# A change to a kernel

A Trainium2 kernel in raw Bass. Each change is traced through the code before it is run; then its result is given, and at the end why.

## The inputs

From the reference program:

~~~python
kernel_name = 'mk_adj_resnorm_d4_adj_r2_1fc909'
~~~

The reference program's inputs, by name, type and shape:

~~~text
x: float32 [4096, 256]
adj: float32 [4096, 4096]
L1_gnn_W: float32 [256, 256]
L2_gnn_W1: float32 [256, 128]
L2_gnn_W2: float32 [128, 128]
L2_gnn_W3: float32 [128, 64]
L2_gnn_W4: float32 [64, 128]
L2_gnn_W5: float32 [128, 128]
L2_gnn_W6: float32 [128, 256]
L3_gnn_W: float32 [256, 256]
L3_gnn_b: float32 [256]
~~~

## The kernel

This version passes the check below. Parts that the changes do not touch are left out, as marked.

~~~python
from contextlib import ExitStack
import concourse.bass as bass
from concourse import mybir
ALU = mybir.AluOpType
ACT = mybir.ActivationFunctionType
AX = mybir.AxisListType
F32 = mybir.dt.float32
F16 = mybir.dt.float16
BF16 = mybir.dt.bfloat16
I32 = mybir.dt.int32
P = 128
LN_EPS = 1e-5
# ... lines 13 to 15 left out
TOP = 2.0 ** 14
TINY = 2.0 ** -100
EXPONENT = 0x7F800000
SLOTS = 4
KEPT = 3
GK = 8
MOB, G1, G2, G3, G4, G5, G6, NORM = range(8)
NAMES = ["mob", "g1", "g2", "g3", "g4", "g5", "g6", "norm"]
class Chain:
    def __init__(self, eng, sem, base=0):
        self.eng, self.sem, self.base, self.n = eng, sem, base, 0
    def __call__(self, ins):
        ins.then_inc(self.sem, 1)
        self.n += 1
        self.eng.wait_ge(self.sem, self.base + self.n)
def build(nc, x, adj, w_mob, w1, w2, w3, w4, w5, w6, w_norm_t, b_rows, out):
    N, D = x.shape
    T = N // P
    K = N // P
    NG = K // GK
    GROUPS = T // SLOTS
    H = w1.shape[1]
    H2 = w3.shape[1]
    WZ = D + 2
    WIDTH = {MOB: D, G1: H, G2: H, G3: H2, G4: H2, G5: H, G6: H, NORM: D}
    CHUNKS = T // 4
    ctx = ExitStack()
    with ctx:
        def sb(name, shape, dt=F32):
            return ctx.enter_context(nc.sbuf_tensor(name, shape, dt))
        made = {}
        def sem(name):
            if name not in made:
                made[name] = ctx.enter_context(nc.semaphore(name))
# ... lines 50 to 72 stand in the diff
                "z_turned": (G4,), "zT_ready": (G4,),
# ... lines 74 to 81 stand in the diff
        Z = sb("Z", [P, T, WZ])
        ZP = sb("ZP", [P, T * 2 * WZ], F16)
        TILE = K * 2 * P
# ... lines 85 to 88 left out
        PAIR = arena[:, 7 * N:9 * N].rearrange("p (g k h i) -> p g k h i", g=NG, k=GK, h=2)
        MASK = arena[:, 9 * N:10 * N].rearrange("p (g k i) -> p g k i", g=NG, k=GK)
# ... lines 91 to 99 stand in the diff
        w1_sb = sb("w1_sb", [P, D // P, H])
        w2_sb = sb("w2_sb", [P, H])
        w3_sb = sb("w3_sb", [P, H2])
        w4_sb = sb("w4_sb", [H2, H])
        w5_sb = sb("w5_sb", [P, H])
        w6_sb = sb("w6_sb", [P, D])
        wnorm_sb = sb("wnorm_sb", [P, D // P, D])
        b_sb = sb("b_sb", [P, D])
# ... lines 108 to 116 left out
        row_inv = sb("row_inv", [P, T])
        row_sum = sb("row_sum", [P, T])
# ... lines 119 to 125 stand in the diff
        norm_bound = sb("norm_bound", [P, T])
        z_max = sb("z_max", [P, 1])
        x_max = sb("x_max", [P, 4])
# ... lines 129 to 134 stand in the diff
        bt = sb("bt", [P, 10, T])
        gt = sb("gt", [P, 24, SLOTS])
        y4 = sb("y4", [P, SLOTS, D])
        xs4 = sb("xs4", [P, SLOTS, D])
        y = y4[:, 0, :]
        xs = xs4[:, 0, :]
        half = y4[:, 1, 0:H]
        r = y4[:, 2, 0:H]
        z4 = y4[:, 3, 0:H]
        xd = y4[:, 3, :]
        yb = y4[:, 1, :]
        yc = y4[:, 2, :]
# ... lines 147 to 153 left out
        TURNED = [[bank[:, 3 * u + c, :].bitcast(F16) for c in range(3)] for u in range(2)]
        x_rows = x.rearrange("(t p) f -> p t f", p=P)
        adj_rows = adj.rearrange("(t p) n -> t p n", p=P)
# ... lines 157 to 163 stand in the diff
            def load_rows(t, b, g):
                sp.dma_start(RAW[:, b, g * GK * P:(g + 1) * GK * P],
# ... lines 166 to 168 left out
            for c in range(4):
                part = slice(c * T // 4, (c + 1) * T // 4)
                sp.dma_start(X[:, part, :], x_rows[:, part, :]).then_inc(sem(f"x_in{c}"), 16)
# ... lines 172 to 178 left out
                sp.dma_start(dst, src).then_inc(sem("weights_in"), 16)
# ... lines 180 to 199 left out
            sp.wait_ge(sem("group_used"), NG * T)
            for g in range(NG):
                sp.wait_ge(sem(f"pairs_stored{g}"), 16 * T)
            def load_half(stage, t, s, half):
                a, z = streamed(stage, half)
                sp.dma_start(RING[:, s % 2, a - KEPT:z - KEPT, :, :].rearrange("p k h i -> p (k h i)"),
                             pairs_dram[t, :, a * 2 * P:z * 2 * P]).then_inc(sem(f"ring_in{s % 2}{half}"), 16)
            def load_kept(c):
                tiles = slice(c * T // 4, (c + 1) * T // 4)
                sp.dma_start(STAY[:, tiles, :, :, :].rearrange("p t k h i -> p t (k h i)"),
                             pairs_dram[tiles, :, 0:KEPT * 2 * P].rearrange("t p f -> p t f")).then_inc(
# ... lines 211 to 221 stand in the diff
                        for half in range(2):
                            used = ("half_used", "agg_done")[half]
                            if not (isinstance(g, int) and s < 2):
                                sp.wait_ge(*at(used, stage, t - 1))
                            elif stage > 0:
                                sp.wait_ge(*at(used, stage - 1, T - 1 + s))
                            load_half(stage, t, s, half)
                        if stage == MOB and isinstance(g, int) and s == 1:
# ... lines 230 to 244 stand in the diff
            zp0 = zp_view("inc")
            def turn_group(n, g):
                pe.wait_ge(sem("rows_split"), n + 1)
                if not (isinstance(n, int) and n < 2):
                    pe.wait_ge(sem("pairs_done"), n - 1)
                    pe.wait_ge(sem("mask_done"), n - 1)
                for c in range(3):
                    for kk in range(GK):
                        mm = pe.transpose(TURNED[g % 2][c][:, kk * P:(kk + 1) * P],
                                          ROWS[:, c, (g * GK + kk) * P:(g * GK + kk + 1) * P], ident16[:, :])
                mm.then_inc(sem("turned"), 1)
            def multiply_group(t, g):
# ... lines 257 to 259 left out
                if g == 0 and not (isinstance(t, int) and t == 0):
                    pe.wait_ge(*at("acc_read", "inc", t))
                for kk in range(GK):
# ... lines 263 to 266 left out
                    def mm(side, lhs, rhs, start=False, stop=False):
# ... lines 268 to 275 left out
            def turn_x(stage, t, src, b):
                pe.wait_ge(*at("acc_read" if stage == NORM else "xs_ready", stage, t + 1))
                pe.wait_ge(*at("xT_ready", stage, t))
                for c in range(D // P):
                    mm = turn(b[:, c * P:(c + 1) * P], src[:, c * P:(c + 1) * P])
                mm.then_inc(sem("xs_turned"), 1)
            def product_x(stage, t, src, w, width, b):
                pe.wait_ge(*at("xT_ready", stage, t + 1))
                pe.wait_ge(*at("prod_read", stage, t))
                for c in range(D // P):
                    mm = pe.matmul(b[:, 0:width], src[:, c * P:(c + 1) * P], w[:, c, :],
                                   start=c == 0, stop=c == D // P - 1)
                mm.then_inc(sem("prod_ready"), 1)
            def pair_of_tiles(i):
                for b in range(2):
                    t = 2 * i + b
                    for g in range(NG):
# ... lines 293 to 298 left out
                        if g == 1:
                            turn_x("inc", t - 1, xs, bank[:, 7, 0:D])
                        if g == 2:
                            product_x("inc", t - 1, xT, wmob_sb, D, bank[:, 7, D:2 * D])
# ... lines 303 to 309 stand in the diff
                pair_of_tiles(i)
            pair_of_tiles(T // 2 - 1)
            turn_x("inc", T - 1, xs, bank[:, 7, 0:D])
            product_x("inc", T - 1, xT, wmob_sb, D, bank[:, 7, D:2 * D])
            def small_turn(stage, t, w):
                pe.wait_ge(*at("acc_read", stage, t + 1))
                pe.wait_ge(*at("rT_ready", stage, t))
                pe.sem_inc(sem("pe_marks"), 1)
                turn(bank[0:w, 6, 0:P], r[:, 0:w]).then_inc(sem("r_turned"), 1)
            def small_product(stage, t, w, weights, wo):
                pe.wait_ge(*at("rT_ready", stage, t + 1))
                pe.wait_ge(*at("small_read", stage, t))
                pe.matmul(bank[:, 7, 0:wo], xT[0:w, 0:P], weights, start=True, stop=True).then_inc(
                    sem("small_ready"), 1)
# ... lines 324 to 331 left out
                    sem("prod_ready"), 1)
            def after(stage, t):
                if stage in (G1, G2):
                    weights, wo = (w2_sb[:, :], H) if stage == G1 else (w3_sb[:, :], H2)
                    return [(8, lambda: small_turn(stage, t, H)),
                            (16, lambda: small_product(stage, t, H, weights, wo))]
                if stage == G4:
                    return [(6, lambda: small_turn(stage, t, H2)),
                            (13, lambda: small_product(stage, t, H2, w4_sb[:, :], H)),
                            (20, lambda: turn_z4(stage, t)), (27, lambda: product_z4(stage, t))]
                if stage == G6:
                    return [(8, lambda: small_turn(stage, t, H)),
                            (16, lambda: small_product(stage, t, H, w6_sb[:, :], D))]
                if stage == NORM:
                    return [(8, lambda: turn_x(stage, t, yb, bank[:, 4, :])),
                            (16, lambda: product_x(stage, t, zT, wnorm_sb, D, bank[:, 5, :]))]
                return []
            def after_group(g):
                steps = []
                for s in range(SLOTS):
                    t = SLOTS * g + s
# ... lines 353 to 359 stand in the diff
                if stage == MOB:
                    acc = bank[:, s, 0:D + 1]
                    if not isinstance(g, int):
# ... lines 363 to 389 stand in the diff
                        n = D + 1 if stage == MOB else D
                        pe.matmul(acc[:, 0:n], high, zp[:, k, 0, 0:n], start=a, stop=False)
                        pe.matmul(acc[:, 0:n], high, zp[:, k, 1, 0:n], start=False, stop=False)
                        mm = pe.matmul(acc[:, 0:n], low, zp[:, k, 0, 0:n], start=False, stop=z)
                    else:
                        pe.matmul(acc[:, 0:2 * w], high, zp[:, k, :, :].rearrange("p h f -> p (h f)"),
                                  start=a, stop=False, skip_group_check=True)
                        mm = pe.matmul(acc[:, w:2 * w], low, zp[:, k, 0, :], start=False, stop=z,
# ... lines 398 to 421 stand in the diff
                                    base=0, pattern=[[-1, P]], channel_multiplier=1).then_inc(sem("ident_ready"), 1)
            pool.wait_ge(sem("ident_ready"), 2)
            nc.gpsimd.tensor_copy(ident16[:, :], ident[:, :]).then_inc(sem("ident_ready"), 1)
            with pool.Fori(0, T) as t:
                pool.wait_ge(*at("xs_ready", "inc", t + 1))
                nc.gpsimd.tensor_copy(X[:, t, :], xs).then_inc(sem("x_kept"), 1)
            with pool.Fori(0, GROUPS) as g:
                pool.wait_ge(*at("xs_ready", MOB, SLOTS * g + SLOTS))
                nc.gpsimd.tensor_copy(X[:, bass.ds(SLOTS * g, SLOTS), :], xs4[:, :, :]).then_inc(
                    sem("x_kept"), 1)
            with pool.Fori(0, T) as t:
                pool.wait_ge(*at("rows_ready", G6, t + 1))
                nc.gpsimd.tensor_copy(X[:, t, :], xs).then_inc(sem("x_kept"), 1)
        @block.scalar
        def _(act):
            def A(*args, **kw):
                return nc.scalar.activation(*args, **kw)
            def A_at(*args, **kw):
                act.sem_inc(sem("act_marks"), 1)
                return A(*args, **kw)
            def split_high(stage, src):
                zp = zp_view(stage)
                w = zp.shape[3]
                act.wait_ge(*at("z_scale_ready", stage, 1))
                for c in range(CHUNKS):
                    A(zp[:, 4 * c:4 * c + 4, 0, :], src[:, 4 * c:4 * c + 4, 0:w], ACT.Copy,
                      scale=z_scale[:, 0:1]).then_inc(sem("z_high_done"), 1)
# ... lines 449 to 454 left out
            def high_rows(t, b, g):
                act.wait_ge(sem("row_scale_ready"), t + 1)
                if not (isinstance(t, int) and t == 0):
                    act.wait_ge(sem("turned"), NG * t + g + 1 - NG)
                A_at(ROWS[:, 0, g * GK * P:(g + 1) * GK * P], RAW[:, b, g * GK * P:(g + 1) * GK * P], ACT.Copy,
                     scale=row_scale[:, bass.ds(t, 1)], accum_out=sum_parts[:, t, g:g + 1]).then_inc(
                         sem("high_rows_done"), 1)
            def copy_mask(n, g):
                act.wait_ge(sem("turned"), n + 1)
# ... lines 464 to 483 left out
                A_at(Z[:, t, 0:D], bank[:, 7, D:2 * D], ACT.Copy).then_inc(sem("prod_read"), 1)
# ... lines 485 to 531 left out
            zp = zp_view(MOB)
# ... lines 533 to 537 left out
            with act.Fori(0, GROUPS) as g:
                act.wait_ge(sem("mob_in1"), g + 1)
# ... lines 540 to 565 left out
                for s in range(SLOTS):
                    keep_xT(MOB, SLOTS * g + s, xT, bank[:, 6, :])
            def keep_half(stage, t, b):
# ... lines 569 to 582 stand in the diff
                        keep_half(stage, t, b)
                        if stage in (G1, G2):
# ... lines 585 to 587 left out
                        if stage == G4:
                            act.wait_ge(*at("z_turned", stage, t + 1))
                            act.wait_ge(*at("prod_ready", stage, t))
# ... lines 591 to 597 stand in the diff
                    keep_xT(NORM, t, zT, bank[:, 4, :])
                    root_var(NORM, t)
                    act.wait_ge(*at("rows_ready", NORM, t + 1))
                    act.dma_start(out_rows[t], xs4[:, b, :]).then_inc(sem(f"out_done{b}"), 16)
            for b in range(2):
                act.wait_ge(sem(f"out_done{b}"), 16 * (T // 2))
# ... lines 604 to 615 stand in the diff
                V.tensor_scalar(z_pair[:, 0:1], z_top[:, 3:4], TOP, None, ALU.mult)
# ... lines 617 to 626 stand in the diff
                for c in range(CHUNKS):
                    for_c = slice(4 * c, 4 * c + 4)
                    dve.wait_ge(*at("z_high_done", stage, c + 1))
                    V.scalar_tensor_tensor(zp[:, for_c, 1, :], src[:, for_c, 0:w], z_scale[:, 0:1],
                                           zp[:, for_c, 0, :], ALU.mult, ALU.subtract).then_inc(
                                               sem("z_low_done"), 1)
# ... lines 633 to 636 left out
            def norm_ready(stage, link, src):
                mean_var(link, src)
                V.tensor_scalar(stat[:, 0:1], mv[:, 0, 1:2], LN_EPS, None, ALU.add).then_inc(sem("var_ready"), 1)
            def norm_rows(stage, link, t, dst, src, ready):
                dve.wait_ge(*at("dev_ready", stage, t + 1))
                link(V.reciprocal(stat[:, 2:3], stat[:, 1:2]))
                V.tensor_scalar(dst, src, mv[:, 0, 0:1], stat[:, 2:3], ALU.subtract, ALU.mult).then_inc(
                    sem(ready), 1)
# ... lines 645 to 661 left out
                    dve.wait_ge(sem("turned"), n + 1 - NG)
# ... lines 663 to 667 left out
                dve.wait_ge(sem("turned"), n + 1)
# ... lines 669 to 691 left out
            def read_sums(t):
# ... lines 693 to 695 left out
                V.scalar_tensor_tensor(y, bank[:, 6, D:2 * D], stat[:, 13:14], yb, ALU.mult, ALU.add).then_inc(
                    sem("acc_read"), 1)
                dve.wait_ge(*at("acc_read", "inc", t + 1))
                norm_ready("inc", link, y)
            def finish_rows(t):
                if not (isinstance(t, int) and t == 0):
                    dve.wait_ge(*at("xs_turned", "inc", t))
                    dve.wait_ge(sem("x_squared"), t)
                    dve.wait_ge(*at("x_kept", "inc", t))
                norm_rows("inc", Chain(dve, sem("dve_read"), READ * t + READ - 1), t, xs, y, "xs_ready")
# ... lines 706 to 708 left out
            for c in range(4):
                dve.wait_ge(sem(f"x_in{c}"), 16)
                part = slice(c * T // 4, (c + 1) * T // 4)
# ... lines 712 to 718 stand in the diff
            scale_of_rows(1)
# ... lines 720 to 774 left out
            V.tensor_tensor(bt[:, 0, :], bt[:, 5, :], bt[:, 6, :], ALU.mult).then_inc(sem("factor_in3"), 1)
# ... lines 776 to 787 left out
            link(magnitude(bt[:, 5, :], bt[:, 4, :]))
            link(magnitude(bt[:, 3, :], gamma1[:, :]))
# ... lines 790 to 812 stand in the diff
                                   ALU.subtract)
            with dve.Fori(0, T) as t:
                dve.wait_ge(*at("z_high_done", MOB, t + 2))
# ... lines 816 to 822 stand in the diff
                link = Chain(dve, sem("dve_mob"), MOB_STEPS * g)
                rows = bass.ds(SLOTS * g, SLOTS)
                for s in range(SLOTS):
                    t = SLOTS * g + s
# ... lines 827 to 840 stand in the diff
                V.tensor_scalar(row(3), row(1), 1.0, None, ALU.mult).then_inc(sem("mob_in2"), 1)
# ... lines 842 to 847 left out
                artanh_in(link, row(10), row(18), row(9), row(16), row(17)).then_inc(sem("mob_in3"), 1)
                dve.wait_ge(sem("mob_out3"), g + 1)
                artanh_out(link, row(19), row(11), row(10), row(18), row(9), row(16), row(17))
                V.tensor_tensor(row(10), row(19), row_sum[:, rows], ALU.mult).then_inc(sem("mob_in4"), 1)
# ... lines 852 to 876 left out
                V.tensor_scalar(row(13), mv[:, :, 1], LN_EPS, None, ALU.add).then_inc(sem("mob_in8"), 1)
                dve.wait_ge(sem("mob_out9"), g + 1)
                link(V.reciprocal(row(15), row(14)))
                dve.wait_ge(*at("xs_turned", MOB, SLOTS * g))
                dve.wait_ge(*at("x_kept", MOB, g))
                for s in range(SLOTS):
                    V.tensor_scalar(xs4[:, s, :], y4[:, s, :], mv[:, s, 0:1], gt[:, 15, s:s + 1], ALU.subtract,
                                    ALU.mult).then_inc(sem("xs_ready"), 1)
# ... lines 885 to 950 stand in the diff
                    norm_ready(NORM, link, y)
                    if not isinstance(i, int):
# ... lines 953 to 960 left out
def kernel(**inputs):
# ... lines 962 to 969 left out
    args = [nc.dram_tensor(f"in_{n}", a.shape, mybir.dt.from_np(a.dtype), kind="ExternalInput").ap()
# ... lines 971 to 975 left out
~~~

## The check

Each version is built for the chip and then run in the instruction-level simulator with its race detector on. The run must end, and the outputs must be finite and agree with the reference within bounds. A version can fail by a data race, a semaphore race, a deadlock, NaN or inf, wrong values, a read of memory that it has not written, or a refusal by the build. The simulator fills memory that was never written with NaN and refuses most reads of bytes that still belong to an earlier tile.

## Change 1, to the kernel above

~~~diff
--- before.py
+++ after.py
@@ -50,23 +50,27 @@
             return made[name]
         def total(name, stage):
             turning = ("inc", MOB, NORM)
-            if name in ("z_max_ready", "z_max_turned", "z_pair_ready", "z_pair_sent", "z_scale_ready"):
+            if name in ("z_max_ready", "z_max_turned"):
+                return 0 if stage == G1 else 1
+            if name in ("z_pair_ready", "z_pair_sent", "z_scale_ready"):
                 return 1
             if name == "z_high_done":
-                return T + 1 if stage == MOB else CHUNKS
+                return {"inc": CHUNKS, MOB: T + 1}.get(stage, 0)
             if name == "z_low_done":
-                return T if stage == MOB else CHUNKS
+                return {"inc": CHUNKS, MOB: T}.get(stage, 0)
+            if name == "z_split":
+                return 0 if stage in ("inc", MOB) else T
             if name == "x_kept" and stage == MOB:
                 return GROUPS
             if name == "dve_scales":
-                return 0 if stage in ("inc", MOB) else 5
+                return {"inc": 0, MOB: 0, G1: 4}.get(stage, 5)
             if name == "dve_conv":
-                return {G3: T, G5: T, G6: 3 * T}.get(stage, 0)
+                return CONV_STEPS.get(stage, 0) * T
             given = {
                 "acc_read": ("inc", *range(8)), "agg_done": tuple(range(8)), "half_used": tuple(range(8)),
                 "xs_ready": ("inc", MOB), "rows_ready": (G6, NORM),
                 "xT_ready": turning, "xs_turned": turning, "x_kept": ("inc", MOB, G6),
-                "prod_ready": (*turning, G4), "prod_read": (*turning, G3, G4, G5, G6),
+                "prod_ready": (*turning, G4), "prod_read": (*turning, G3, G4, G5),
                 "var_ready": ("inc", G6, NORM), "dev_ready": ("inc", G6, NORM),
                 "half_ready": (G1, G2, G3, G4, G5, G6), "rT_ready": (G1, G2, G4, G6),
                 "r_turned": (G1, G2, G4, G6), "small_ready": (G1, G2, G4, G6), "small_read": (G1, G2, G4, G6),
@@ -74,8 +78,10 @@
             }[name]
             return T if stage in given else 0
         def at(name, stage, value):
-            before = ["inc", *range(8)]
+            early = name[:2] == "z_" and name != "z_split" or name == "dve_scales"
+            before = ["inc", MOB, G1, NORM, G2, G3, G4, G5, G6] if early else ["inc", *range(8)]
             return sem(name), sum(total(name, s) for s in before[:before.index(stage)]) + value
+        CONV_STEPS = {G1: 1, G2: 1, G3: 2, G4: 1, G5: 2, G6: 4}
         pairs_dram = nc.dram_tensor("adj_pairs", [T, P, K * 2 * P], F16, kind="Internal").ap()
         bank = ctx.enter_context(nc.psum_tensor("bank", [P, 8, 512], F32))
         X = sb("X", [P, T, D])
@@ -91,9 +97,11 @@
         STAY = arena[:, 0:T * KEPT * 2 * P].rearrange("p (t k h i) -> p t k h i", k=KEPT, h=2, i=P)
         RING = arena[:, T * KEPT * 2 * P:(T * KEPT + 2 * (K - KEPT)) * 2 * P].rearrange(
             "p (s k h i) -> p s k h i", s=2, h=2, i=P)
-        SPARE = ZP[:, T * 2 * H:T * 2 * H + T * 2 * P].rearrange("p (t h i) -> p t h i", h=2, i=P)
+        ZB = Z[:, :, :].rearrange("p t f -> p (t f)").bitcast(F16)
+        SPARES = [place[:, T * 2 * H:T * 2 * H + T * 2 * P].rearrange("p (t h i) -> p t h i", h=2, i=P)
+                  for place in (ZP, ZB)]
         def kept(stage):
-            return KEPT if stage in (MOB, NORM) else KEPT + 1
+            return KEPT if stage == MOB else KEPT + (2 if stage in (G2, G3, G4, G5) else 1)
         def streamed(stage, half):
             return (kept(stage), K // 2 + 1) if half == 0 else (K // 2 + 1, K)
         wmob_sb = sb("wmob_sb", [P, D // P, D])
@@ -119,7 +127,15 @@
         x_sq = sb("x_sq", [P, T])
         m_sq = sb("m_sq", [P, T])
         z_bound = sb("z_bound", [P, T])
-        unscale = sb("unscale", [P, T])
+        unscales = sb("unscales", [P, 2, T])
+        unscale_norm = sb("unscale_norm", [P, T])
+        norm_factor = sb("norm_factor", [P, T])
+        inv_degree = sb("inv_degree", [P, T])
+        w_tops = sb("w_tops", [P, 8])
+        row_top = sb("row_top", [P, 1])
+        ones_col = sb("ones_col", [P, 1])
+        w_sums = sb("w_sums", [1, 8])
+        gains = sb("gains", [1, 8])
         z_factor = sb("z_factor", [P, T])
         gamma1 = sb("gamma1", [P, T])
         deg_root = sb("deg_root", [P, T])
@@ -129,6 +145,7 @@
         z_top = sb("z_top", [1, 4])
         z_pair = sb("z_pair", [1, 2])
         z_scale = sb("z_scale", [P, 2])
+        z_keep = sb("z_keep", [P, 2])
         stat = sb("stat", [P, 16])
         roots_in = sb("roots_in", [P, 3, T])
         roots = sb("roots", [P, 3, T])
@@ -157,7 +174,10 @@
         out_rows = out.rearrange("(t p) f -> t p f", p=P)
         def zp_view(stage):
             w = WZ if stage == MOB else (D if stage == "inc" else WIDTH[stage])
-            return ZP[:, 0:T * 2 * w].rearrange("p (t h f) -> p t h f", h=2, f=w)
+            place = ZB if stage in (G1, G3, G5, NORM) else ZP
+            return place[:, 0:T * 2 * w].rearrange("p (t h f) -> p t h f", h=2, f=w)
+        def unscale_of(stage):
+            return unscale_norm if stage == NORM else unscales[:, stage % 2, :]
         block = ctx.enter_context(nc.Block())
         @block.sync
         def _(sp):
@@ -211,11 +231,13 @@
                                  sem("kept_in"), 16)
             load_kept(0)
             for stage in range(8):
+                def load_spare(n):
+                    sp.dma_start(SPARES[n].rearrange("p t h i -> p t (h i)"),
+                                 pairs_dram[:, :, (KEPT + n) * 2 * P:(KEPT + n + 1) * 2 * P].rearrange(
+                                     "t p f -> p t f")).then_inc(sem(f"spare_in{n}"), 16)
                 if stage == G1:
                     sp.wait_ge(*at("agg_done", MOB, T))
-                    sp.dma_start(SPARE.rearrange("p t h i -> p t (h i)"),
-                                 pairs_dram[:, :, KEPT * 2 * P:(KEPT + 1) * 2 * P].rearrange(
-                                     "t p f -> p t f")).then_inc(sem("spare_in"), 16)
+                    load_spare(0)
                 def load_group(g):
                     for s in range(SLOTS):
                         t = SLOTS * g + s
@@ -230,15 +252,19 @@
                             for c in range(1, 4):
                                 load_kept(c)
                 load_group(0)
+                if stage == G1:
+                    sp.wait_ge(*at("z_split", G1, T))
+                    load_spare(1)
                 with sp.Fori(1, GROUPS) as g:
                     load_group(g)
         @block.tensor
         def _(pe):
             def turn(dst, src):
                 return pe.transpose(dst, src, ident[:, :])
-            def scale_steps(stage):
+            def turn_max(stage):
                 pe.wait_ge(*at("z_max_ready", stage, 1))
                 turn(bank[0:1, 7, 0:P], z_max[:, :]).then_inc(sem("z_max_turned"), 1)
+            def send_scale(stage):
                 pe.wait_ge(*at("z_pair_ready", stage, 1))
                 pe.matmul(bank[:, 7, 256:258], ones[:, :], z_pair[:, :], start=True, stop=True).then_inc(
                     sem("z_pair_sent"), 1)
@@ -303,7 +329,8 @@
             pe.wait_ge(sem("ident_ready"), 3)
             turn_group(0, 0)
             turn_group(1, 1)
-            scale_steps("inc")
+            turn_max("inc")
+            send_scale("inc")
             pe.wait_ge(sem("weights_in"), 16 * 9)
             pair_of_tiles(0)
             with pe.Fori(1, T // 2 - 1) as i:
@@ -353,7 +380,12 @@
                     steps.append((8 * s + 2, lambda t=t, s=s: turn_x(MOB, t, xs4[:, s, :], bank[:, 6, :])))
                     steps.append((8 * s + 6, lambda t=t: product_x(MOB, t, xT, w1_sb, H, bank[:, 7, :])))
                 return steps
-            def aggregate(stage, g, s, steps, fresh=False):
+            def sum_tops():
+                pe.wait_ge(sem("tops_ready"), 1)
+                turn(bank[0:1, 7, 0:P], row_top[:, :])
+                pe.matmul(bank[0:1, 7, 384:392], ones_col[:, :], w_tops[:, :], start=True, stop=True).then_inc(
+                    sem("tops_sent"), 1)
+            def aggregate(stage, g, s, steps, fresh=False, ks=(0, K)):
                 t = SLOTS * g + s
                 w = WIDTH[stage]
                 zp = zp_view(stage)
@@ -363,27 +395,29 @@
                         pe.wait_ge(*at("acc_read", stage, t + 1 - SLOTS))
                 else:
                     acc = bank[:, s % 2, :]
-                    if not (isinstance(g, int) and s < 2):
+                    if ks[0] == 0:
                         pe.wait_ge(*at("acc_read", stage, t - 1))
                 halves = [streamed(stage, half)[0] for half in range(2)]
-                for k in range(K):
+                for k in range(*ks):
                     if fresh and k == 0 and stage == MOB:
                         pe.wait_ge(sem("kept_in"), 16 * 4)
                     if fresh and k == KEPT and stage == G1:
-                        pe.wait_ge(sem("spare_in"), 16)
+                        pe.wait_ge(sem("spare_in0"), 16)
+                    if fresh and k == KEPT + 1 and stage == G2:
+                        pe.wait_ge(sem("spare_in1"), 16)
                     if k in halves:
                         pe.wait_ge(sem(f"ring_in{s % 2}{halves.index(k)}"),
                                    16 * (T // 2 * stage + 1) + 16 * (2 * g + s // 2))
                     for when, step in steps:
                         if when == k:
                             step()
-                    if fresh and (stage == MOB or k % 4 == 0):
-                        pe.wait_ge(*at("z_low_done", stage, (k if stage == MOB else k // 4) + 1))
+                    if fresh:
+                        pe.wait_ge(*at("z_low_done" if stage == MOB else "z_split", stage, k + 1))
                     a, z = k == 0, k == K - 1
                     if k < KEPT:
                         high, low = STAY[:, t, k, 0, :], STAY[:, t, k, 1, :]
                     elif k < kept(stage):
-                        high, low = SPARE[:, t, 0, :], SPARE[:, t, 1, :]
+                        high, low = SPARES[k - KEPT][:, t, 0, :], SPARES[k - KEPT][:, t, 1, :]
                     else:
                         high, low = RING[:, s % 2, k - KEPT, 0, :], RING[:, s % 2, k - KEPT, 1, :]
                     if stage in (MOB, NORM):
@@ -398,24 +432,51 @@
                                        skip_group_check=True)
                     if k == K // 2:
                         mm.then_inc(sem("half_used"), 1)
-                mm.then_inc(sem("agg_done"), 1)
-            def group(stage, g, first):
+                if ks[1] == K:
+                    mm.then_inc(sem("agg_done"), 1)
+            def first_group(stage):
+                if stage == MOB:
+                    extra = {2: [(4, sum_tops), (16, lambda: send_scale(G1))],
+                             3: [(4, lambda: turn_max(NORM)), (16, lambda: send_scale(NORM))]}
+                    for s in range(SLOTS):
+                        aggregate(stage, 0, s, extra.get(s, []), fresh=s == 0)
+                    return
+                if stage == G1:
+                    ready = K - SLOTS
+                    aggregate(stage, 0, 0, [], fresh=True, ks=(0, ready))
+                    aggregate(stage, 0, 1, [], ks=(0, ready))
+                    for _, step in after_group(GROUPS - 1):
+                        step()
+                    aggregate(stage, 0, 0, [], fresh=True, ks=(ready, K))
+                    aggregate(stage, 0, 1, [], ks=(ready, K))
+                    turned, product = (step for _, step in after(stage, 0))
+                    turned1, product1 = (step for _, step in after(stage, 1))
+                    aggregate(stage, 0, 2, [(4, lambda: turn_max(G2)), (7, turned), (10, lambda: send_scale(G2)),
+                                            (13, product), (19, turned1), (25, product1)])
+                    aggregate(stage, 0, 3, after(stage, 2))
+                    return
                 for s in range(SLOTS):
-                    if stage == MOB:
-                        steps = after_group(g - 1) if s == SLOTS - 1 and not first else []
-                    else:
-                        steps = after(stage, SLOTS * g + s - 1) if not (first and s == 0) else []
-                    aggregate(stage, g, s, steps, fresh=first and s == 0)
+                    steps = list(after(stage - 1, T - 1) if s == 0 else after(stage, s - 1))
+                    if s == 1 and stage < G6:
+                        steps += [(3, lambda: turn_max(stage + 1)), (12, lambda: send_scale(stage + 1))]
+                    aggregate(stage, 0, s, steps, fresh=s == 0)
+            turn_max(MOB)
+            send_scale(MOB)
             for stage in range(8):
-                scale_steps(stage)
-                group(stage, 0, True)
+                first_group(stage)
                 with pe.Fori(1, GROUPS) as g:
-                    group(stage, g, False)
-                for _, step in (after_group(GROUPS - 1) if stage == MOB else after(stage, T - 1)):
-                    step()
+                    for s in range(SLOTS):
+                        if stage == MOB:
+                            steps = after_group(g - 1) if s == SLOTS - 1 else []
+                        else:
+                            steps = after(stage, SLOTS * g + s - 1)
+                        aggregate(stage, g, s, steps)
+            for _, step in after(NORM, T - 1):
+                step()
         @block.gpsimd
         def _(pool):
             nc.gpsimd.memset(ident[:, :], 0.0).then_inc(sem("ident_zero"), 1)
+            nc.gpsimd.memset(ones_col[:, :], 1.0)
             nc.gpsimd.memset(ones[:, :], 1.0).then_inc(sem("ident_ready"), 1)
             pool.wait_ge(sem("ident_zero"), 1)
             nc.gpsimd.affine_select(out=ident[:, :], in_=ident[:, :], compare_op=ALU.not_equal, fill=1.0,
@@ -569,14 +630,14 @@
                 w = WIDTH[stage]
                 act.wait_ge(*at("agg_done", stage, t + 1))
                 act.wait_ge(*at("acc_read", stage, t))
-                A_at(half[:, 0:w], bank[:, b, w:2 * w], ACT.Copy, scale=unscale[:, bass.ds(t, 1)]).then_inc(
+                A_at(half[:, 0:w], bank[:, b, w:2 * w], ACT.Copy, scale=unscale_of(stage)[:, bass.ds(t, 1)]).then_inc(
                     sem("half_ready"), 1)
             def keep_rT(stage, t, func):
                 w = WIDTH[stage]
                 act.wait_ge(*at("r_turned", stage, t + 1))
                 A(xT[0:w, 0:P], bank[0:w, 6, 0:P], func).then_inc(sem("rT_ready"), 1)
             for stage in (G1, G2, G3, G4, G5, G6):
-                split_high(stage, Z)
+                act.wait_ge(*at("z_scale_ready", stage, 1))
                 with act.Fori(0, T // 2) as i:
                     for b in range(2):
                         t = 2 * i + b
@@ -591,7 +652,6 @@
                             A(zT[:, 0:P], bank[:, 4, 0:P], ACT.Copy).then_inc(sem("zT_ready"), 1)
                         if stage == G6:
                             root_var(stage, t)
-            split_high(NORM, Z)
             with act.Fori(0, T // 2) as i:
                 for b in range(2):
                     t = 2 * i + b
@@ -604,12 +664,18 @@
         @block.vector
         def _(dve):
             V = nc.vector
-            def scales(stage, link, bounds, two_axes=False):
+            def find_max(stage, bounds, two_axes=False):
                 V.tensor_reduce(z_max[:, :], bounds, AX.XY if two_axes else AX.X, ALU.max,
                                 apply_absolute_value=True).then_inc(sem("z_max_ready"), 1)
-                dve.wait_ge(*at("z_max_turned", stage, 1))
-                link(V.tensor_reduce(z_top[:, 0:1], bank[0:1, 7, 0:P], AX.X, ALU.max))
-                link(V.tensor_scalar(z_top[:, 1:2], z_top[:, 0:1], TINY, None, ALU.max))
+            def scales(stage, link):
+                gain, top = gains[:, stage:stage + 1] if stage in range(G1, NORM) else 1.0, gains[:, G1:G1 + 1]
+                if stage == G1:
+                    gain = 1.0
+                else:
+                    dve.wait_ge(*at("z_max_turned", stage, 1))
+                    top = z_top[:, 0:1]
+                    link(V.tensor_reduce(top, bank[0:1, 7, 0:P], AX.X, ALU.max))
+                link(V.tensor_scalar(z_top[:, 1:2], top, gain, TINY, ALU.mult, ALU.max))
                 link(V.tensor_scalar(z_top[:, 2:3].bitcast(I32), z_top[:, 1:2].bitcast(I32), EXPONENT, None,
                                      ALU.bitwise_and))
                 link(V.reciprocal(z_top[:, 3:4], z_top[:, 2:3]))
@@ -617,10 +683,28 @@
                 V.tensor_scalar(z_pair[:, 1:2], z_top[:, 2:3], 1.0 / TOP, None, ALU.mult).then_inc(
                     sem("z_pair_ready"), 1)
                 dve.wait_ge(*at("z_pair_sent", stage, 1))
-                V.tensor_copy(z_scale[:, :], bank[:, 7, 256:258]).then_inc(sem("z_scale_ready"), 1)
-                if stage != "inc":
-                    dve.wait_ge(*at("z_scale_ready", stage, 1))
-                    link(V.tensor_scalar(unscale[:, :], row_inv[:, :], z_scale[:, 1:2], None, ALU.mult))
+                if stage == "inc":
+                    V.tensor_copy(z_scale[:, :], bank[:, 7, 256:258]).then_inc(sem("z_scale_ready"), 1)
+                    return
+                link(V.tensor_copy(z_scale[:, :], bank[:, 7, 256:258]))
+                if stage == MOB:
+                    V.tensor_scalar(z_factor[:, :], bt[:, 8, :], z_scale[:, 0:1], None, ALU.mult)
+                if stage == NORM:
+                    V.tensor_scalar(norm_factor[:, :], deg_root[:, :], z_scale[:, 0:1], None, ALU.mult)
+                    V.scalar_tensor_tensor(unscale_norm[:, :], row_inv[:, :], z_scale[:, 1:2], roots[:, 2, :],
+                                           ALU.mult, ALU.mult).then_inc(sem("z_scale_ready"), 1)
+                else:
+                    V.tensor_scalar(unscale_of(stage)[:, :], row_inv[:, :], z_scale[:, 1:2], None,
+                                    ALU.mult).then_inc(sem("z_scale_ready"), 1)
+                dve.wait_ge(*at("z_scale_ready", stage, 1))
+            def write_z(link, stage, t, src, factor):
+                zp = zp_view(stage)
+                link(V.tensor_scalar(zp[:, t, 0, :], src, factor, None, ALU.mult))
+                V.scalar_tensor_tensor(zp[:, t, 1, :], src, factor, zp[:, t, 0, :], ALU.mult,
+                                       ALU.subtract).then_inc(sem("z_split"), 1)
+            def bound_z(t, src, done):
+                V.tensor_reduce(z_bound[:, bass.ds(t, 1)], src, AX.X, ALU.max,
+                                apply_absolute_value=True).then_inc(sem(done), 1)
             def split_low(stage, src):
                 zp = zp_view(stage)
                 w = zp.shape[3]
@@ -712,7 +796,8 @@
                 V.tensor_reduce(x_max[:, c:c + 1], X[:, part, :], AX.XY, ALU.max,
                                 apply_absolute_value=True).then_inc(sem("x_topped"), 1)
             dve.wait_ge(sem("x_topped"), 4)
-            scales("inc", Chain(dve, sem("dve_start")), x_max[:, :])
+            find_max("inc", x_max[:, :])
+            scales("inc", Chain(dve, sem("dve_start")))
             copy_pairs(0, 0, 0)
             copy_pairs(1, 0, 1)
             split_low("inc", X)
@@ -790,23 +875,10 @@
             link(V.tensor_tensor(z_bound[:, :], bt[:, 5, :], bt[:, 3, :], ALU.max))
             link(V.reciprocal(bt[:, 2, :], dn))
             link(V.scalar_tensor_tensor(deg_root[:, :], bt[:, 9, :], 0.0, bt[:, 2, :], ALU.is_gt, ALU.mult))
+            V.tensor_tensor(inv_degree[:, :], deg_root[:, :], deg_root[:, :], ALU.mult)
             link(V.tensor_scalar(norm_bound[:, :], deg_root[:, :], float(D) ** 0.5, None, ALU.mult))
-            V.tensor_reduce(z_max[:, :], z_bound[:, :], AX.X, ALU.max).then_inc(sem("z_max_ready"), 1)
-            dve.wait_ge(*at("z_max_turned", MOB, 1))
-            link(V.tensor_reduce(z_top[:, 0:1], bank[0:1, 7, 0:P], AX.X, ALU.max))
-            link(V.tensor_scalar(z_top[:, 1:2], z_top[:, 0:1], TINY, None, ALU.max))
-            link(V.tensor_scalar(z_top[:, 2:3].bitcast(I32), z_top[:, 1:2].bitcast(I32), EXPONENT, None,
-                                 ALU.bitwise_and))
-            link(V.reciprocal(z_top[:, 3:4], z_top[:, 2:3]))
-            V.tensor_scalar(z_pair[:, 0:1], z_top[:, 3:4], TOP, None, ALU.mult)
-            V.tensor_scalar(z_pair[:, 1:2], z_top[:, 2:3], 1.0 / TOP, None, ALU.mult).then_inc(
-                sem("z_pair_ready"), 1)
-            dve.wait_ge(*at("z_pair_sent", MOB, 1))
-            link(V.tensor_copy(z_scale[:, :], bank[:, 7, 256:258]))
-            link(V.tensor_scalar(unscale[:, :], row_inv[:, :], z_scale[:, 1:2], None, ALU.mult))
-            V.tensor_scalar(z_factor[:, :], bt[:, 8, :], z_scale[:, 0:1], None, ALU.mult).then_inc(
-                sem("z_scale_ready"), 1)
-            dve.wait_ge(*at("z_scale_ready", MOB, 1))
+            find_max(MOB, z_bound[:, :])
+            scales(MOB, link)
             zp = zp_view(MOB)
             dve.wait_ge(*at("z_high_done", MOB, 1))
             V.scalar_tensor_tensor(zp[:, :, 1, D], gamma1[:, :], z_scale[:, 0:1], zp[:, :, 0, D], ALU.mult,
@@ -816,7 +888,31 @@
                 V.scalar_tensor_tensor(zp[:, t, 1, 0:D], Z[:, t, 0:D], z_factor[:, bass.ds(t, 1)],
                                        zp[:, t, 0, 0:D], ALU.mult, ALU.subtract).then_inc(
                                            sem("z_low_done"), 1)
-            MOB_STEPS = 54
+            V.memset(w_tops[:, :], 0.0).then_inc(sem("w_tops_empty"), 1)
+            dve.wait_ge(sem("w_tops_empty"), 1)
+            dve.wait_ge(sem("weights_in"), 16 * 9)
+            V.tensor_reduce(w_tops[:, 0:2], w1_sb[:, :, :], AX.X, ALU.max, apply_absolute_value=True)
+            for n, (w_sb, rows_in) in enumerate(((w2_sb, P), (w3_sb, P), (w4_sb, H2), (w5_sb, P))):
+                V.tensor_reduce(w_tops[0:rows_in, G2 + n:G2 + n + 1], w_sb[:, :], AX.X, ALU.max,
+                                apply_absolute_value=True)
+            V.tensor_reduce(row_top[:, :], row_inv[:, :], AX.X, ALU.max).then_inc(sem("tops_ready"), 1)
+            dve.wait_ge(sem("tops_sent"), 1)
+            link = Chain(dve, sem("dve_gains"))
+            link(V.tensor_reduce(z_top[:, 0:1], bank[0:1, 7, 0:P], AX.X, ALU.max))
+            link(V.tensor_copy(w_sums[:, :], bank[0:1, 7, 384:392]))
+            link(V.tensor_scalar(gains[:, G4:G4 + 1], z_top[:, 0:1], 2.0 * TOP, None, ALU.mult))
+            V.tensor_scalar(gains[:, G6:G6 + 1], gains[:, G4:G4 + 1], 1.0, None, ALU.mult)
+            V.tensor_scalar(gains[:, G2:G3 + 1], w_sums[:, G2:G3 + 1], gains[:, G4:G4 + 1], None, ALU.mult)
+            V.tensor_scalar(gains[:, G5:G5 + 1], w_sums[:, G4:G4 + 1], w_sums[:, G5:G5 + 1], gains[:, G4:G4 + 1],
+                            ALU.mult, ALU.mult)
+            link(V.tensor_scalar(gains[:, G1:G1 + 1], w_sums[:, 0:1], w_sums[:, 1:2], float(D) ** 0.5,
+                                 ALU.add, ALU.mult))
+            find_max(NORM, norm_bound[:, :])
+            scales(G1, Chain(dve, *at("dve_scales", G1, 0)))
+            V.tensor_scalar(z_keep[:, :], z_scale[:, :], 1.0, None, ALU.mult).then_inc(sem("z_kept"), 1)
+            dve.wait_ge(sem("z_kept"), 1)
+            scales(NORM, Chain(dve, *at("dve_scales", NORM, 0)))
+            MOB_STEPS = 58
             def row(n):
                 return gt[:, n, :]
             with dve.Fori(0, GROUPS) as g:
@@ -827,14 +923,14 @@
                     dve.wait_ge(*at("agg_done", MOB, t + 1))
                     V.tensor_scalar(Z[:, t, 0:D + 1], bank[:, s, 0:D + 1], 1.0, None, ALU.mult).then_inc(sem("acc_read"), 1)
                 dve.wait_ge(*at("acc_read", MOB, SLOTS * g + SLOTS))
-                link(V.tensor_tensor(row(15), Z[:, rows, D], unscale[:, rows], ALU.mult))
+                link(V.tensor_tensor(row(15), Z[:, rows, D], unscales[:, 0, rows], ALU.mult))
                 link(V.tensor_scalar(row(16), row(15), 0.0, 2.0, ALU.is_ge, ALU.mult))
                 link(V.tensor_scalar(row(17), row(16), -1.0, None, ALU.add))
                 link(magnitude(row(18), row(15)))
                 link(V.tensor_scalar(row(16), row(18), EPS, None, ALU.max))
                 link(V.tensor_tensor(row(15), row(16), row(17), ALU.mult))
                 link(V.reciprocal(row(16), row(15)))
-                V.tensor_tensor(row(0), row(16), unscale[:, rows], ALU.mult).then_inc(sem("mob_in1"), 1)
+                V.tensor_tensor(row(0), row(16), unscales[:, 0, rows], ALU.mult).then_inc(sem("mob_in1"), 1)
                 dve.wait_ge(sem("mob_out1"), g + 1)
                 link(V.tensor_scalar(row(15), row(1), -1.0, 1.0, ALU.mult, ALU.add))
                 V.tensor_scalar(row(2), row(15), EPS, None, ALU.max)
@@ -885,66 +981,66 @@
                 for s in range(SLOTS):
                     t = SLOTS * g + s
                     dve.wait_ge(*at("prod_ready", MOB, t + 1))
-                    V.tensor_scalar(Z[:, t, 0:H], bank[:, 7, 0:H], 1.0, None, ALU.mult)
-                    V.tensor_reduce(z_bound[:, bass.ds(t, 1)], bank[:, 7, 0:H], AX.X, ALU.max,
-                                    apply_absolute_value=True).then_inc(sem("prod_read"), 1)
+                    write_z(link, G1, t, bank[:, 7, 0:H], z_keep[:, 0:1])
+                    bound_z(t, bank[:, 7, 0:H], "prod_read")
                 assert link.n == MOB_STEPS, link.n
-            dve.wait_ge(*at("prod_read", MOB, T))
+            def finish_conv(stage, i, b):
+                w = WIDTH[stage]
+                t = 2 * i + b
+                first = isinstance(t, int) and t == 0
+                link = Chain(dve, *at("dve_conv", stage, CONV_STEPS[stage] * t))
+                scale = z_scale[:, 0:1]
+                if first and stage < G6:
+                    dve.wait_ge(*at("small_read" if stage in (G2, G3) else "prod_read", stage - 1, T))
+                    find_max(stage + 1, z_bound[:, :])
+                dve.wait_ge(*at("half_ready", stage, t + 1))
+                V.scalar_tensor_tensor(r[:, 0:w], bank[:, b, 0:w], unscale_of(stage)[:, bass.ds(t, 1)],
+                                       half[:, 0:w], ALU.mult, ALU.add).then_inc(sem("acc_read"), 1)
+                if first and stage < G6:
+                    scales(stage + 1, Chain(dve, *at("dve_scales", stage + 1, 0)))
+                if stage in (G3, G5):
+                    dve.wait_ge(*at("acc_read", stage, t + 1))
+                    link(V.tensor_scalar(y[:, 0:w], r[:, 0:w], 0.0, None, ALU.max))
+                    write_z(link, stage + 1, t, y[:, 0:w], scale)
+                    bound_z(t, y[:, 0:w], "prod_read")
+                    return
+                dve.wait_ge(*at("small_ready", stage, t + 1))
+                if stage in (G1, G2):
+                    wo = WIDTH[stage + 1]
+                    write_z(link, stage + 1, t, bank[:, 7, 0:wo], scale)
+                    bound_z(t, bank[:, 7, 0:wo], "small_read")
+                elif stage == G4:
+                    V.tensor_scalar(z4[:, :], bank[:, 7, 0:H], 0.0, None, ALU.max).then_inc(sem("small_read"), 1)
+                    dve.wait_ge(*at("prod_ready", stage, t + 1))
+                    write_z(link, stage + 1, t, bank[:, 5, 0:H], scale)
+                    bound_z(t, bank[:, 5, 0:H], "prod_read")
+                else:
+                    V.scalar_tensor_tensor(y, bank[:, 7, 0:D], 0.0, X[:, t, :], ALU.max, ALU.add).then_inc(
+                        sem("small_read"), 1)
+                    dve.wait_ge(*at("small_read", stage, t + 1))
+                    norm_ready(stage, link, y)
+                    dve.wait_ge(*at("x_kept", stage, t))
+                    norm_rows(stage, link, t, xs, y, "rows_ready")
+                    dve.wait_ge(*at("rows_ready", stage, t + 1))
+                    write_z(link, NORM, t, xs, norm_factor[:, bass.ds(t, 1)])
+                assert link.n == CONV_STEPS[stage], link.n
             for stage in (G1, G2, G3, G4, G5, G6):
-                w = WIDTH[stage]
-                scales(stage, Chain(dve, *at("dve_scales", stage, 0)), z_bound[:, :])
-                split_low(stage, Z)
-                steps = {G3: 1, G5: 1, G6: 3}.get(stage, 0)
-                with dve.Fori(0, T // 2) as i:
+                for b in range(2):
+                    finish_conv(stage, 0, b)
+                with dve.Fori(1, T // 2) as i:
                     for b in range(2):
-                        t = 2 * i + b
-                        link = Chain(dve, *at("dve_conv", stage, steps * t))
-                        dve.wait_ge(*at("half_ready", stage, t + 1))
-                        V.scalar_tensor_tensor(r[:, 0:w], bank[:, b, 0:w], unscale[:, bass.ds(t, 1)], half[:, 0:w],
-                                               ALU.mult, ALU.add).then_inc(sem("acc_read"), 1)
-                        if stage in (G3, G5):
-                            dve.wait_ge(*at("acc_read", stage, t + 1))
-                            link(V.tensor_scalar(Z[:, t, 0:w], r[:, 0:w], 0.0, None, ALU.max))
-                            V.tensor_reduce(z_bound[:, bass.ds(t, 1)], Z[:, t, 0:w], AX.X, ALU.max).then_inc(
-                                sem("prod_read"), 1)
-                            continue
-                        dve.wait_ge(*at("small_ready", stage, t + 1))
-                        if stage in (G1, G2):
-                            wo, src, done = (H if stage == G1 else H2), bank[:, 7, :], "small_read"
-                        elif stage == G4:
-                            V.tensor_scalar(z4[:, :], bank[:, 7, 0:H], 0.0, None, ALU.max).then_inc(
-                                sem("small_read"), 1)
-                            wo, src, done = H, bank[:, 5, :], "prod_read"
-                            dve.wait_ge(*at("prod_ready", stage, t + 1))
-                        else:
-                            V.scalar_tensor_tensor(y, bank[:, 7, 0:D], 0.0, X[:, t, :], ALU.max, ALU.add).then_inc(
-                                sem("small_read"), 1)
-                            dve.wait_ge(*at("small_read", stage, t + 1))
-                            norm_ready(stage, link, y)
-                            dve.wait_ge(*at("x_kept", stage, t))
-                            norm_rows(stage, link, t, xs, y, "rows_ready")
-                            dve.wait_ge(*at("rows_ready", stage, t + 1))
-                            V.tensor_scalar(Z[:, t, 0:D], xs, deg_root[:, bass.ds(t, 1)], None, ALU.mult).then_inc(
-                                sem("prod_read"), 1)
-                            continue
-                        V.tensor_scalar(Z[:, t, 0:wo], src[:, 0:wo], 1.0, None, ALU.mult)
-                        V.tensor_reduce(z_bound[:, bass.ds(t, 1)], src[:, 0:wo], AX.X, ALU.max,
-                                        apply_absolute_value=True).then_inc(sem(done), 1)
-                        assert link.n == steps, link.n
-                dve.wait_ge(*at("prod_read" if stage in (G3, G4, G5, G6) else "small_read", stage, T))
+                        finish_conv(stage, i, b)
             dve.wait_ge(*at("x_kept", G6, T))
-            scales(NORM, Chain(dve, *at("dve_scales", NORM, 0)), norm_bound[:, :])
-            split_low(NORM, Z)
             OUT_STEPS = 4
             def out_pair(i):
                 for b in range(2):
                     t = 2 * i + b
                     link = Chain(dve, sem("dve_out"), OUT_STEPS * t)
                     dve.wait_ge(*at("agg_done", NORM, t + 1))
-                    V.scalar_tensor_tensor(yb, bank[:, b, 0:D], unscale[:, bass.ds(t, 1)], Z[:, t, 0:D],
+                    V.scalar_tensor_tensor(yb, bank[:, b, 0:D], unscale_norm[:, bass.ds(t, 1)], X[:, t, :],
                                            ALU.mult, ALU.add).then_inc(sem("acc_read"), 1)
                     dve.wait_ge(*at("prod_ready", NORM, t + 1))
-                    V.scalar_tensor_tensor(yc, bank[:, 5, 0:D], deg_root[:, bass.ds(t, 1)], b_sb[:, :],
+                    V.scalar_tensor_tensor(yc, bank[:, 5, 0:D], inv_degree[:, bass.ds(t, 1)], b_sb[:, :],
                                            ALU.mult, ALU.add).then_inc(sem("prod_read"), 1)
                     dve.wait_ge(*at("prod_read", NORM, t + 1))
                     link(V.scalar_tensor_tensor(y, yc, 0.0, X[:, t, :], ALU.max, ALU.add))
~~~

### Trace

1. The diff, hunk by hunk.
- `total`/`at`: new counts for `z_*`, `z_split`, `dve_scales`, `dve_conv`. `prod_read` loses G6. Early names use the order inc, MOB, G1, NORM, G2..G6.
- `ZB` is Z viewed as fp16. `SPARES` has one block in ZP and one in ZB. `kept` becomes 3, 4 or 5.
- New small tensors: `unscales` (two slots), `unscale_norm`, `norm_factor`, `inv_degree`, `w_tops`, `row_top`, `ones_col`, `w_sums`, `gains`, `z_keep`.
- `zp_view` alternates between ZP and ZB.
- Sync: `load_spare(0)` and `load_spare(1)`.
- PE: `turn_max`, `send_scale`, `sum_tops`, all on bank 7. `aggregate` takes `ks`; `first_group` interleaves stages.
- Pool: a memset of `ones_col`.
- ACT: `split_high` is gone from G1 to NORM.
- DVE: `find_max`, `scales`, `write_z`, `bound_z`, the gains block, `MOB_STEPS` 58, `finish_conv`, and a NORM output rescaled to read X.

2. Shapes. `bank[:, 7, D:2 * D]` ends at column 512, with D = 256. The untouched steps reach k = 30, and K = 32 is consistent with them (T = 32, GROUPS = 8). `w2_sb` is [P,H], so H = 128; take H2 = 64. ZP and Z each hold 32·2·258 = 16512 fp16 values.

3. Do the views fit? A spare covers 8192..16384, below 16512. G1 in ZB covers 0..8192, G3 0..4096, NORM 0..16384. NORM overlays `SPARES[1]`, but `kept(G6)` = `kept(NORM)` = 4, so G6 and NORM read only `SPARES[0]`. RING needs 24576 + 2·29·256 = 39424 of 40960 elements. All fit.

4. Does `write_z(G1)` in the MOB loop destroy Z rows still wanted? Tile t is written at floats 128t..128t+128, and row t lies at 258t. Group g writes below 512(g+1); the next group's rows start at 1032(g+1). Only group 0 overlaps its own rows 0 and 1, after `xs4` was made from y4. `load_spare(1)` waits for `z_split` G1 = 32, after the last write. ACT's Z reads in this loop are in left-out lines, upstream of y4 by the visible chain of `mob_out` waits.

5. Other reuse. G2's planes go into ZP during G1, after `half_ready` G1, which needs `agg_done` G1, issued after all PE reads for MOB. G3's planes go into ZB during G2, again behind that stage's `agg_done`. NORM's planes go into ZB in G6, after the reads of G5 and of the second spare. These hold.

6. Semaphore counts. `z_max_ready`: inc 1, MOB 2, NORM 3, G2 4. DVE issues `find_max(NORM)` before `scales(G1)`, and G1 counts 0. `z_pair_ready`: MOB 2, G1 3, NORM 4, G2 5, the issue order on both engines. `z_split` uses the natural order and is incremented in MOB (for G1), G1 (for G2), up to G6 (for NORM).

7. Chain counts. `scales(G1)` links multiply, and, reciprocal, copy = 4; the others but `inc` add the reduce = 5. MOB's 54 grows by four `write_z` links to 58. CONV: G3 and G5 are relu + write = 2; G6 is the old 3 + 1 = 4; the rest 1. Each matches.

8. Does G1's split deadlock? With ks (0,28) the waits reach `z_split` 28. At s = 3 of MOB group 7, PE issues `after_group(6)`, so tiles 24..27 come. PE then issues `after_group(7)` and finishes k = 28..31. Ring halves start at 4 and 17, both inside (0,28). Sync refills the first half of the buffer for tile 2 after `half_used` 1, and the second half only after `agg_done` 1. No cycle.

9. Other stage joins. Tile 0 of G5 runs `after(G4, 31)` at 6, 13, 20, 27, and `z_split` tile 31 is needed only at k = 31. `turn_max(stage+1)` at k = 3 needs `find_max`, which waits only for the previous stage's T reads. `acc_read` is issued before `scales`, so `small_turn` can pass. The accumulator waits at t = 0 and 1 ask for T-1 and T of the previous stage, which frees banks 0 and 1.

10. Gains start: does `sum_tops` close? DVE sends `tops_ready` after its MOB low parts. PE reaches it in tile 2 of MOB, then `send_scale(G1)` at k = 16, then NORM's two steps in tile 3. DVE finishes these before its MOB loop, and PE asks for `acc_read` only at g = 1. `ones_col` is written before the memset that counts `ident_ready`; each Pool core does its share in order, and PE waited for 3.

11. Scale values overwritten? `z_scale` for G1 is saved in `z_keep` before NORM overwrites it. `scales(G3)` writes `unscales` slot 1 in G2, after ACT's last G1 `half_ready`. NORM uses its own tensor.

12. Bank 7. In G4 tile 1, `send_scale` is at k = 12 and `small_product(0)` at 13. DVE copies `bank[:, 7, 256:258]` after `z_pair_sent`; the product writes columns 0..127 and waits for `rT_ready` 1 and `small_read` 0. Does any wait put the copy first? None does. The same holds for `product` at 13 in G1, for G2 at k = 16, and for `turn_max(NORM)` against G1's copy. The bytes are disjoint. The Trainium skill's PSUM page says a TensorE write and a VectorE read in one bank and quadrant collide even in disjoint columns. On the chip this is a hazard; in a run it shows only if banks are compared rather than bytes.

13. Does bank 7 data get overwritten before a read? `turn_max` waits for a `z_max_ready` that follows the last product's read. `small_product(0)` follows `send_scale`, which needs `z_pair_ready`, so `z_top` was already reduced. No value is lost.

14. Arithmetic. NORM formerly formed (A·u + x·d) @ W · d. Now it is (A·u·roots2 + x) @ W · d², equal if `roots[:, 2, :]` is 1/d, consistent with `reciprocal(…, dn)`. The gain columns pair as w2→G2, w3→G3, w4·w5→G5, with G4 and G6 relu only, each bounding stage+1 from the measured `z_bound`. The factor max(row_inv)·2·TOP bounds the aggregate if `row_scale` follows row sums; those lines are left out. If it followed row maxima, fp16 could overflow.

15. Operands and space. `write_z` has one PSUM tensor, and its output is in SBUF. `w_tops[0:rows_in]` starts at partition 0. Growth is about 0.7 KiB per partition; the total cannot be formed.

16. Weighing. Counts, buffer lifetimes and order close. The riskiest new access is DVE's copy of `bank[:, 7, 256:258]` beside PE's next product. It is byte-disjoint, and its data is ordered by `dve.wait_ge(*at("z_pair_sent", stage, 1))`. A bank-level complaint is the main alternative, then an overflow from the hidden row scale. A pass is the more likely forecast.

Verdict before the run: it passes the check (chance of passing: 66 in 100).

### Result

The version failed with a data race.

~~~text
PsumBankConflict: PSUM bank conflict (core 0): PE WRITE(bank) and the earlier DVE READ(bank) both use PSUM bank 7, partitions 0-31, and nothing orders them: the earlier instruction is DVE instruction #1335 and engine PE is only synchronized with DVE instructions through #1334.
Prior Instruction I-12209 : DVE TensorCopy wait:S[z_pair_sent]>=3 out=[dt.float32@z_scale_set:[[2, 128], [1, 2]]] in=[dt.float32@bank_set+3840:[[4096, 128], [1, 2]]]  update:S[dve_scales]++1
Current Instruction I-3175 :  PE Matmult wait:S[z_max_ready]>=3 out=[dt.float32@bank_set+3584:[[4096, 1], [1, 128]]] in=[dt.float32@ident_set:[[128, 128], [1, 128]], dt.float32@z_max_set:[[1, 128], [1, 1]]] start_tensor_calc=True stop_tensor_calc=True is_transpose=True tile_size=(128, 32) tile_position=(0, 0)  update:S[z_max_turned]++1
~~~

## Trying a fix

Step 12 found it: PE's `turn_max(NORM)` (I-3175, `z_max_ready` 3) rewrites bank 7 while DVE #1335, the `z_scale` copy of `scales(G1)` (I-12209, `z_pair_sent` 3), may still read it. PE must await `z_scale_ready`; inside `send_scale`, that also guards G1, G2 and G4's products.

~~~diff
--- before.py
+++ after.py
@@ -269,4 +269,5 @@
                 pe.matmul(bank[:, 7, 256:258], ones[:, :], z_pair[:, :], start=True, stop=True).then_inc(
                     sem("z_pair_sent"), 1)
+                pe.wait_ge(*at("z_scale_ready", stage, 1))
             zp0 = zp_view("inc")
             def turn_group(n, g):
~~~

Each `z_scale_ready` increment follows the copy of bank 7 on DVE, so every later PE write there is ordered. The counts 1 to 8 match the issue order inc, MOB, G1, NORM, G2 to G6. After `z_pair_sent`, DVE needs nothing more from PE before that increment, so no cycle forms. The stages after the stop have not run: an fp16 overflow through `gains`, or another race there, remains possible. A pass is more likely. Chance of passing: 75 in 100.

The patched version passed the check.

The run confirms that the wait in `send_scale` cures the conflict; the patched version was not run on a chip. It adds more order than needed. PE's aggregation matmuls in other banks also stop until `z_scale_ready`, so their overlap with the last part of the scale step, from PE's send to that count, is given up. The part between `turn_max` and `send_scale` can still overlap them. The wait is redundant where a later one already ordered the copy, as at MOB before `tops_ready`. The forecast's "The counts 1 to 8" is false: nine stages give 1 to 9.

## Why change 1 failed

The rule that decides is bank × quadrant, not bytes: it stands in the message and on the Trainium skill's PSUM page, so disjoint columns do not separate two engines.

In the kernel before the change, `scale_steps` was followed by the fresh waits on `z_low_done`, counted after the copy.

A chip is exposed too: that page reports PSUM_COLLISION and wrong read data when such accesses overlap. Whether they would overlap in time here was not tried on a chip.

The trace in hindsight. Step 12 reached the fault and let it go. It found no ordering wait, quoted the bank rule, then left open whether a run compares banks or bytes. The check counts a PSUM bank conflict as a race, so an unordered pair in one bank and quadrant already decided the forecast.

Step 13 closed only on lost values: the `z_max_ready` for NORM follows earlier reads, but not G1's copy, because `find_max(NORM, ...)` precedes `scales(G1, ...)`.

Step 16 leaned on `dve.wait_ge(*at("z_pair_sent", stage, 1))`, which orders PE's matmul before the copy and says nothing about PE's next write. Its claim that the order closes is therefore false for bank 7.

The missing order that step 12 names at the products in G1, G2 and G4 is real too, and the patched version closes it with the wait at the end of `send_scale`.

To carry over. When a change hoists a PSUM round trip into other work, find for each engine read the wait that holds back the next TensorE write to that bank and quadrant, even at disjoint columns. A wait that orders the producer before the read does not do this.
